# A change to a kernel

A Trainium2 kernel in Tile for eight cores. Each change is traced through the code before it is run; then its result is given, and at the end why.

## The inputs

From the reference program:

~~~python
kernel_name = 'mk_prb_d1_jaxref_r8_e9d5bd'
_drawn_inputs = setup_float32
def setup_float32(seed: int=0):
    np.random.seed(seed)
    _w = jnp.asarray
    def _L0_attn_setup():
        import jax, jax.numpy as jnp
        import numpy as np
        EMB, KDIM, B, S = (128, 64, 8, 256)
        key = jax.random.key(0)
        kx, kq, kk, kv1, kv2 = jax.random.split(key, 5)
        def xavier(k, shape):
            fan_in, fan_out = shape
            lim = (6.0 / (fan_in + fan_out)) ** 0.5
            return jax.random.uniform(k, shape, jnp.float32, -lim, lim)
        return {'x': jax.random.normal(kx, (B, S, EMB), jnp.float32), 'w_q': xavier(kq, (EMB, KDIM)), 'w_k': xavier(kk, (EMB, KDIM)), 'w_v1': xavier(kv1, (EMB, KDIM)), 'w_v2': xavier(kv2, (KDIM, EMB))}
    _L0_attn_in = _L0_attn_setup()
    def _L0_ffn_setup():
        import jax, jax.numpy as jnp
        import numpy as np
        E = 16
        H = 128
        F = 256
        TOP_K = 1
        B, S = (2, 128)
        key = jax.random.key(0)
        ks = jax.random.split(key, 7)
        s = 0.02
        return {'hidden_states': jax.random.normal(ks[0], (B, S, H), jnp.float32), 'w_router': jax.random.normal(ks[1], (E, H), jnp.float32) * s, 'gate_up_proj': jax.random.normal(ks[2], (E, H, 2 * F), jnp.float32) * s, 'down_proj': jax.random.normal(ks[3], (E, F, H), jnp.float32) * s, 'w_gate': jax.random.normal(ks[4], (F, H), jnp.float32) * s, 'w_up': jax.random.normal(ks[5], (F, H), jnp.float32) * s, 'w_down': jax.random.normal(ks[6], (H, F), jnp.float32) * s}
    _L0_ffn_in = _L0_ffn_setup()
    _d = {'L0_attn_x': _L0_attn_in['x'], 'L0_attn_w_q': _L0_attn_in['w_q'], 'L0_attn_w_k': _L0_attn_in['w_k'], 'L0_attn_w_v1': _L0_attn_in['w_v1'], 'L0_attn_w_v2': _L0_attn_in['w_v2'], 'L0_ffn_w_router': _L0_ffn_in['w_router'], 'L0_ffn_gate_up_proj': _L0_ffn_in['gate_up_proj'], 'L0_ffn_down_proj': _L0_ffn_in['down_proj'], 'L0_ffn_w_gate': _L0_ffn_in['w_gate'], 'L0_ffn_w_up': _L0_ffn_in['w_up'], 'L0_ffn_w_down': _L0_ffn_in['w_down']}
    _x0 = _d['L0_attn_x']
    _d['L0_attn_x'] = jax.random.normal(jax.random.fold_in(jax.random.key(0), 1), (4, 1024, 128), dtype=_x0.dtype)
    del _x0
    return _d
def setup_float32(seed=0):
    import zlib
    import numpy as np
    out = dict(_drawn_inputs(seed))
    spreads = {}
    factors = {'L0_ffn_w_router': 8.0,
     'L0_ffn_gate_up_proj': 8.0,
     'L0_ffn_down_proj': 8.0,
     'L0_ffn_w_gate': 6.961,
     'L0_ffn_w_up': 6.905,
     'L0_ffn_w_down': 6.879}
    for name, (base, spread) in spreads.items():
        noise = np.random.default_rng([zlib.crc32(name.encode()), seed]).standard_normal(out[name].shape)
        drawn = base * np.exp(spread * noise) if base else spread * noise
        out[name] = jnp.asarray(drawn.astype(out[name].dtype))
    for name, factor in factors.items():
        out[name] = (out[name] * factor).astype(out[name].dtype)
    return out
def setup_inputs():
    return {k: jnp.asarray(v).astype(jnp.bfloat16) for k, v in setup_float32(0).items()}
~~~

## The kernel

This version passes the check below.

~~~python
import concourse.bass as bass
import concourse.tile as tile
from concourse import mybir
from concourse.libnrt import (
    PhysicalAddress,
    get_dma_mask_from_physical,
    logical_to_physical_core_id,
)
F32 = mybir.dt.float32
BF = mybir.dt.bfloat16
I16 = mybir.dt.int16
I32 = mybir.dt.int32
ACT = mybir.ActivationFunctionType
OP = mybir.AluOpType
AX = mybir.AxisListType
NEG = -1.0e30
EPS = 1e-5
MAGIC = 12582912.0
def input_shard_spec():
    return {"L0_attn_x": (("core_a", "core_b"), None, None)}
def kernel(tc, ins, outs):
    nc = tc.nc
    x = ins["L0_attn_x"]
    out = outs[0]
    import contextlib
    with contextlib.ExitStack() as st:
        cst = st.enter_context(tc.sbuf_pool(name="cst", bufs=1))
        wk = st.enter_context(tc.sbuf_pool(name="wk", bufs=1))
        ps = st.enter_context(tc.psum_pool(name="ps", bufs=4))
        ps2 = st.enter_context(tc.psum_pool(name="ps2", bufs=2))
        st.enter_context(
            tc.manual_schedule(
                engines={
                    mybir.EngineType.PE, mybir.EngineType.Activation, mybir.EngineType.DVE,
                    mybir.EngineType.SP, mybir.EngineType.Pool,
                }
            )
        )
        uid = [0]
        def bank(dtype=F32, shape=(128, 512)):
            uid[0] += 1
            return ps.tile(list(shape), dtype, name=f"bk{uid[0]}", tag="bk")
        def busy(dst, n):
            for _ in range(n):
                nc.tensor.matmul(
                    dst.rearrange("p (a b) -> p a b", a=4), ones[:], ones[:].unsqueeze(1).broadcast_to([128, 4, 128]),
                    start=True, stop=True,
                )
        def warm(dst, n):
            for _ in range(n):
                nc.tensor.matmul(dst, ones[:], ones[:], start=True, stop=True)
        def pair(dtype=F32, w=512):
            uid[0] += 1
            return ps2.tile([128, 2, w], dtype, name=f"pr{uid[0]}", tag="pr")
        def sb(name, shape, dtype=BF):
            return wk.tile(list(shape), dtype, name=name)
        xa = sb("xa", [128, 4, 2, 128])
        nc.sync.dma_start(out=xa[:], in_=x[0].rearrange("(j p two) e -> p j two e", two=2, p=128))
        wr = sb("wr", [16, 128])
        nc.scalar.dma_start(out=wr[:], in_=ins["L0_ffn_w_router"][:, :])
        nc.scalar.preload_act_table_set("natural_log_exp_and_others")
        wqkv = sb("wqkv", [128, 3, 64])
        nc.sync.dma_start(out=wqkv[:, 0, :], in_=ins["L0_attn_w_q"][:, :])
        nc.sync.dma_start(out=wqkv[:, 1, :], in_=ins["L0_attn_w_k"][:, :])
        nc.sync.dma_start(out=wqkv[:, 2, :], in_=ins["L0_attn_w_v1"][:, :])
        wv2 = sb("wv2", [64, 128])
        nc.sync.dma_start(out=wv2[:], in_=ins["L0_attn_w_v2"][:, :])
        wsh = sb("wsh", [128, 6, 128])
        nc.sync.dma_start(
            out=wsh[:, 0:2, :], in_=ins["L0_ffn_w_gate"].rearrange("(p c) h -> p c h", c=2)
        )
        nc.sync.dma_start(
            out=wsh[:, 2:4, :], in_=ins["L0_ffn_w_up"].rearrange("(p c) h -> p c h", c=2)
        )
        wdn = sb("wdn", [128, 256])
        nc.sync.dma_start(out=wdn[:], in_=ins["L0_ffn_w_down"][:, :])
        W = sb("W", [128, 16, 768])
        nc.sync.dma_start(
            out=W[:, :, 0:512], in_=ins["L0_ffn_gate_up_proj"].rearrange("e h f -> h e f")
        )
        nc.sync.dma_start(
            out=W[:, :, 512:768].rearrange("p e (c h) -> p e c h", c=2),
            in_=ins["L0_ffn_down_proj"].rearrange("e (p c) h -> p e c h", c=2),
        )
        hv = nc.vector.partition_id() % 2
        ha = nc.scalar.partition_id() % 2
        hp = nc.gpsimd.partition_id() % 2
        def mk(name, shape, dtype, fill):
            t = cst.tile(list(shape), dtype, name=name)
            nc.gpsimd.memset(t[:], fill)
            return t
        ones = mk("ones", [128, 128], BF, 1.0)
        idb = cst.tile([128, 128], BF, name="idb")
        nc.gpsimd.affine_select(idb[:], ones[:], [[-1, 128]], OP.is_equal, 0.0, base=0, channel_multiplier=1)
        cen = cst.tile([128, 128], BF, name="cen")
        nc.gpsimd.memset(cen[:], -1.0 / 128)
        nc.gpsimd.affine_select(cen[:], cen[:], [[-1, 128]], OP.not_equal, 127.0 / 128, base=0, channel_multiplier=1)
        eps = mk("eps", [128, 1], F32, EPS)
        one1 = mk("one1", [128, 1], F32, 1.0)
        rst = mk("rst", [128, 4, 16], F32, 1.0)
        nc.gpsimd.memset(rst[:, :, 0:1], 0.0)
        lt = cst.tile([128, 128], BF, name="lt")
        nc.gpsimd.affine_select(lt[:], ones[:], [[1, 128]], OP.is_gt, 0.0, base=0, channel_multiplier=-1)
        base8 = cst.tile([128, 4, 16], BF, name="base8")
        nc.gpsimd.iota(base8[:], [[0, 4], [8, 16]], base=0, channel_multiplier=0, allow_small_or_imprecise_dtypes=True)
        npc = cst.tile([128, 1], F32, name="npc")
        nc.gpsimd.iota(npc[0:64, :], [[0, 1]], base=0, channel_multiplier=-1, allow_small_or_imprecise_dtypes=True)
        nc.gpsimd.iota(npc[64:128, :], [[0, 1]], base=-1024, channel_multiplier=-1, allow_small_or_imprecise_dtypes=True)
        zer = mk("zer", [128, 128], BF, 0.0)
        mm = cst.tile([128, 2, 128], BF, name="mm")
        nc.gpsimd.affine_select(mm[:, 0, :], zer[:], [[-1, 128]], OP.is_gt, NEG, base=0, channel_multiplier=1)
        nc.gpsimd.affine_select(mm[:, 1, :], zer[:], [[-1, 128]], OP.is_ge, NEG, base=0, channel_multiplier=1)
        mo = cst.tile([128, 128], BF, name="mo")
        nc.gpsimd.tensor_copy(mo[:], mm[:, bass.ds(hp, 1), :].rearrange("p o k -> p (o k)"))
        iot = cst.tile([128, 16, 64], I16, name="iot")
        nc.gpsimd.iota(iot[:], [[1024, 16], [1, 64]], base=0, channel_multiplier=0)
        vaug = cst.tile([128, 8, 129], BF, name="vaug")
        nc.gpsimd.memset(vaug[:, :, 128:129], 1.0)
        onesf = mk("onesf", [128, 128], F32, 1.0)
        idf = cst.tile([128, 128], F32, name="idf")
        nc.gpsimd.affine_select(idf[:], onesf[:], [[-1, 128]], OP.is_equal, 0.0, base=0, channel_multiplier=1)
        io2 = cst.tile([128, 896], I16, name="io2")
        nc.gpsimd.iota(io2[:], [[1, 896]], base=0, channel_multiplier=0)
        npo = cst.tile([128, 7], F32, name="npo")
        nc.gpsimd.iota(npo[:], [[-128, 7]], base=0, channel_multiplier=-1, allow_small_or_imprecise_dtypes=True)
        av = pair()
        busy(av[:, 1, :], 4)
        wm = av[:, 1, 0:128]
        t_wr = bank(BF, (128, 1024))
        nc.tensor.transpose(t_wr[:, 0:16], wr[:], idb[0:16, 0:16])
        xo = sb("xo", [128, 4, 128])
        xt = sb("xt", [128, 4, 128])
        nc.vector.tensor_copy(xo[:], xa[:, :, bass.ds(hv, 1), :].rearrange("p j o e -> p j (o e)"))
        nc.scalar.copy(xt[:], xa[:, :, bass.ds(1 - ha, 1), :].rearrange("p j o e -> p j (o e)"))
        srcs = (xo, xt)
        def two(name, shape, dtype=F32):
            return [sb(f"{name}{u}", shape, dtype) for u in range(2)]
        bs, dd, d2, m2, sv, var, lnv, rs, nmr = (
            two(n, [128, 4, 6] if n == "bs" else [128, 4])
            for n in ("bs", "dd", "d2", "m2", "sv", "var", "lnv", "rs", "nmr")
        )
        xs = two("xs", [128, 4, 128], BF)
        xn = xs[0]
        xnT = two("xnT", [128, 4, 128], BF)
        def bn(u, j):
            nc.vector.bn_stats(bs[u][:, j, :], srcs[u][:, j, :])
        def stat(u, k):
            b = bs[u]
            if k == 0:
                nc.vector.tensor_sub(dd[u][:], b[:, :, 1], b[:, :, 4])
                nc.vector.tensor_add(sv[u][:], b[:, :, 2], b[:, :, 5])
            elif k == 1:
                nc.vector.scalar_tensor_tensor(d2[u][:], dd[u][:], 0.25, dd[u][:], OP.mult, OP.mult)
            elif k == 2:
                nc.vector.scalar_tensor_tensor(var[u][:], sv[u][:], 1.0 / 128, d2[u][:], OP.mult, OP.add)
                nc.vector.tensor_add(m2[u][:], b[:, :, 1], b[:, :, 4])
            else:
                nc.vector.scalar_tensor_tensor(nmr[u][:], m2[u][:], -0.5, rs[u][:], OP.mult, OP.mult)
        def rsq(u):
            nc.scalar.activation(lnv[u][:], var[u][:], ACT.Ln, bias=eps[:])
            nc.scalar.activation(rs[u][:], lnv[u][:], ACT.Exp, scale=-0.5)
        def norm(eng, u, j):
            eng.tensor_scalar(
                xs[u][:, j, :], srcs[u][:, j, :], rs[u][:, j : j + 1], nmr[u][:, j : j + 1], OP.mult, OP.add
            )
        def transp(u):
            t_n = bank(BF, (128, 1024))
            for j in range(4):
                nc.tensor.transpose(t_n[:, j * 128 : (j + 1) * 128], xs[u][:, j, :], idb[:])
                if u == 0:
                    warm(wm, 2)
            nc.scalar.copy(xnT[u][:], t_n[:, 0:512].rearrange("p (a b) -> p a b", a=4))
        bn(0, 0)
        bn(0, 1)
        wr0 = sb("wr0", [128, 16])
        nc.vector.tensor_copy(wr0[:], t_wr[:, 0:16])
        t_x = bank(BF, (128, 1024))
        for j in range(4):
            nc.tensor.transpose(t_x[:, j * 128 : (j + 1) * 128], xo[:, j, :], idb[:])
        xrT = sb("xrT", [128, 512])
        nc.scalar.copy(xrT[:], t_x[:, 0:512])
        wcp = bank()
        nc.tensor.matmul(wcp[:, 0:16], cen[:], wr0[:], start=True, stop=True)
        wrT = sb("wrT", [128, 32])
        warm(wm, 2)
        bn(0, 2)
        bn(0, 3)
        nc.vector.tensor_copy(wrT[:, 0:16], wcp[:, 0:16])
        stat(0, 0)
        nc.vector.tensor_sub(wrT[:, 16:32], wcp[:, 0:16], wrT[:, 0:16])
        stat(0, 1)
        bn(1, 0)
        stat(0, 2)
        t_qkv = bank(BF, (128, 1024))
        for i in range(3):
            nc.tensor.transpose(t_qkv[0:64, i * 128 : (i + 1) * 128], wqkv[:, i, :], idb[:])
        wT = sb("wT", [64, 3, 128])
        nc.scalar.copy(wT[:], t_qkv[0:64, 0:384].rearrange("p (a b) -> p a b", a=3))
        rsq(0)
        for j in (1, 2, 3):
            bn(1, j)
        lg = bank()
        for j in range(4):
            for i in range(2):
                nc.tensor.matmul(
                    lg[:, j * 16 : j * 16 + 16], xrT[:, j * 128 : (j + 1) * 128], wrT[:, 16 * i : 16 * i + 16],
                    start=(i == 0), stop=(i == 1),
                )
        l = lg[:, 0:64].rearrange("p (j e) -> p j e", j=4)
        warm(wm, 2)
        nc.tensor.matmul(av[:, 0, 0:128], wT[:, 0, :], wT[:, 1, :], start=True, stop=True)
        nc.tensor.matmul(av[:, 0, 128:256], wT[:, 2, :], wv2[:], start=True, stop=True)
        A = sb("A", [128, 128])
        nc.scalar.mul(A[:], av[:, 0, 0:128], 0.125)
        t_s = pair(BF, 1024)
        for i in range(4):
            nc.tensor.transpose(t_s[:, 0, i * 128 : (i + 1) * 128], wsh[:, i, :], idb[:])
        wshT = sb("wshT", [128, 4, 128])
        nc.scalar.copy(wshT[:], t_s[:, 0, 0:512].rearrange("p (a b) -> p a b", a=4))
        av2 = bank()
        wm = av2[:, 0:128]
        warm(wm, 6)
        stat(1, 0)
        stat(0, 3)
        stat(1, 1)
        norm(nc.vector, 0, 0)
        stat(1, 2)
        rsq(1)
        for j in (1, 2, 3):
            norm(nc.vector, 0, j)
        xoT = xnT[0][:].rearrange("p a b -> p (a b)")
        mx = sb("mx", [128, 4], F32)
        oh0 = sb("oh0", [128, 4, 16], F32)
        cum = sb("cum", [128, 64], F32)
        oh = sb("oh", [128, 4, 16], BF)
        Wv = sb("Wv", [128, 128])
        nc.scalar.copy(Wv[:], av[:, 0, 128:256])
        sg = sb("sg", [128, 4], F32)
        sc = sb("sc", [128, 4], F32)
        nc.vector.reduce_max(mx[:], l, axis=AX.X)
        nc.vector.tensor_mul(sg[:], mx[:], rs[0][:])
        nc.scalar.activation(sg[:], sg[:], ACT.Exp, scale=-1.0)
        transp(0)
        warm(wm, 6)
        stat(1, 3)
        for j in (2, 3):
            norm(nc.gpsimd, 1, j)
        xof = sb("xof", [128, 4, 128], F32)
        nc.gpsimd.tensor_copy(xof[:], xo[:])
        nc.vector.tensor_tensor(oh0[:], l, mx[:].unsqueeze(2).broadcast_to([128, 4, 16]), OP.is_ge)
        norm(nc.vector, 1, 0)
        nc.vector.tensor_tensor_scan(
            cum[:], rst[:].rearrange("p j e -> p (j e)"), oh0[:].rearrange("p j e -> p (j e)"), 0.0, OP.mult, OP.add
        )
        norm(nc.vector, 1, 1)
        nc.vector.tensor_scalar(sg[:], sg[:], 1.0, None, OP.add)
        ohf = oh[:].rearrange("p j e -> p (j e)")
        nc.vector.scalar_tensor_tensor(
            ohf, cum[:], 1.0, oh0[:].rearrange("p j e -> p (j e)"), OP.is_equal, OP.mult
        )
        nc.vector.reciprocal(sc[:], sg[:])
        qp = bank()
        nc.tensor.matmul(qp[:], A[:], xoT, start=True, stop=True)
        qA = sb("qA", [128, 512])
        nc.scalar.copy(qA[:], qp[:])
        rk = bank()
        b8f = base8[:].rearrange("p j e -> p (j e)")
        nc.tensor.matmul(rk[:, 0:64], ones[:], b8f, start=True, stop=False)
        nc.tensor.matmul(rk[:, 0:64], lt[:], ohf, start=False, stop=False)
        for s_ in (1, 2, 3):
            nc.tensor.matmul(rk[:, 16 * s_ : 64], ones[:], ohf[:, 0 : 64 - 16 * s_], start=False, stop=False)
        for j in range(4):
            nc.tensor.matmul(rk[:, 64:80], ones[:], ohf[:, 16 * j : 16 * j + 16], start=False, stop=(j == 3))
        transp(1)
        cmx = sb("cmx", [1, 1], I32)
        cnt = sb("cnt", [128, 16], F32)
        t4 = sb("t4", [128, 4, 16], F32)
        pos = sb("pos", [128, 4], F32)
        phl = sb("phl", [128, 2, 4])
        nc.vector.tensor_mul(t4[:], rk[:, 0:64].rearrange("p (j e) -> p j e", j=4), oh[:])
        nc.vector.reduce_sum(pos[:], t4[:], axis=AX.X)
        nc.scalar.copy(cnt[:], rk[:, 64:80])
        masks = (mm[:, 1, :], mo[:])
        nm = [sb(f"nm{j}", [128, 1], F32) for j in range(4)]
        Dm = [sb(f"Dm{j}", [128, 128]) for j in range(4)]
        P = [sb(f"P{j}", [128, 1024]) for j in range(4)]
        iof = iot[:].rearrange("p e s -> p (e s)")
        def mkP(eng, j):
            eng.tensor_scalar(P[j][:], iof, pos[:, j : j + 1], sc[:, j : j + 1], OP.is_equal, OP.mult)
        def values(u):
            vp = bank()
            for i in range(4):
                nc.tensor.matmul(vp[:, i * 128 : (i + 1) * 128], xnT[u][:, i, :], Wv[:], start=True, stop=True)
            nc.scalar.copy(vaug[:, 4 * u : 4 * u + 4, 0:128], vp[:].rearrange("p (a b) -> p a b", a=4))
        def stile(j):
            if j < 2:
                return bank()[:, 0 : 256 * (j + 1)].rearrange("p (u n) -> p u n", u=2)
            return pair()[:, :, 0 : 128 * (j + 1)]
        def score(j):
            n = 128 * (j + 1)
            sp = stile(j)
            one = j < 2
            for u in range(2):
                nc.tensor.matmul(
                    sp[:, u, 0:n], qA[:, j * 128 : (j + 1) * 128],
                    xnT[u][:, 0 : j + 1, :].rearrange("p a b -> p (a b)"),
                    start=(u == 0 or not one), stop=False,
                )
                nc.tensor.matmul(
                    sp[:, u, n - 128 : n], idb[:], masks[u], start=False, stop=(u == 1 or not one)
                )
            return sp
        def row_max(j, sp):
            nc.vector.reduce_max(nm[j][:], sp, axis=AX.XY)
            nc.vector.tensor_scalar(Dm[j][:], idb[:], nm[j][:], -1.0, OP.mult, OP.mult)
        PA = [sb(f"PA{j}", [128, 2, j + 1, 128]) for j in range(4)]
        def prob(j):
            n = 128 * (j + 1)
            sp = stile(j)
            one = j < 2
            for u in range(2):
                for i in range(j + 1):
                    nc.tensor.matmul(
                        sp[:, u, i * 128 : (i + 1) * 128], xnT[u][:, i, :], qA[:, j * 128 : (j + 1) * 128],
                        start=(i == 0 and (u == 0 or not one)), stop=False,
                    )
                nc.tensor.matmul(sp[:, u, j * 128 : n], masks[u], idb[:], start=False, stop=False)
            for u in range(2):
                nc.tensor.matmul(
                    sp[:, u, 0:n].rearrange("p (i q) -> p i q", q=128), ones[:],
                    Dm[j][:].unsqueeze(1).broadcast_to([128, j + 1, 128]),
                    start=False, stop=(u == 1 or not one),
                )
            nc.scalar.activation(PA[j][:].rearrange("p u i q -> p u (i q)"), sp, ACT.Exp)
        res = sb("res", [128, 4, 128], F32)
        ri = sb("ri", [128, 4], F32)
        def attend(j, op_):
            for i in range(j + 1):
                for u in range(2):
                    nc.tensor.matmul(
                        op_, PA[j][:, u, i, :], vaug[:, 4 * u + i, :],
                        start=(i == 0 and u == 0), stop=(i == j and u == 1),
                    )
        def attend_out(j, op_):
            nc.vector.reciprocal(ri[:, j : j + 1], op_[:, 128:129])
            nc.vector.scalar_tensor_tensor(res[:, j, :], op_[:, 0:128], ri[:, j : j + 1], xof[:, j, :], OP.mult, OP.add)
        sh = sb("sh", [128, 2, 2, 512])
        shp = []
        for c in range(2):
            shp.append(pair())
            for q in range(2):
                nc.tensor.matmul(shp[c][:, q, :], wshT[:, 2 * q + c, :], xoT, start=True, stop=True)
        s0 = score(0)
        nc.gpsimd.tensor_copy(phl[:, 0, :], pos[:])
        nc.gpsimd.tensor_sub(phl[:, 1, :], pos[:], phl[:, 0, :])
        mkP(nc.gpsimd, 3)
        mkP(nc.vector, 0)
        row_max(0, s0)
        nc.vector.reduce_max(cmx[:], rk[0:1, 64:80], axis=AX.X)
        s1 = score(1)
        nc.scalar.copy(sh[:, :, 0, :], shp[0][:])
        pr = bank()
        for j in range(4):
            for q in range(2):
                nc.tensor.matmul(
                    pr[:, j * 128 : (j + 1) * 128], phl[:, q, j : j + 1].broadcast_to([128, 128]), idb[:],
                    start=(q == 0), stop=(q == 1),
                )
        prs = sb("prs", [128, 512], I16)
        nc.scalar.activation(prs[:], pr[:], ACT.Identity, bias=npc[:])
        row_max(1, s1)
        prob(0)
        nc.scalar.copy(sh[:, :, 1, :], shp[1][:])
        mkP(nc.vector, 1)
        s2 = score(2)
        row_max(2, s2)
        prob(1)
        mkP(nc.vector, 2)
        s3 = score(3)
        row_max(3, s3)
        values(0)
        values(1)
        t_d = bank(BF, (128, 1024))
        wdv = wdn[:].rearrange("p (f c) -> p c f", c=2)
        for c in range(2):
            nc.tensor.transpose(t_d[:, c * 128 : (c + 1) * 128], wdv[:, c, :], idb[:])
        wdT = sb("wdT", [128, 2, 128])
        nc.scalar.copy(wdT[:], t_d[:, 0:256].rearrange("p (a b) -> p a b", a=2))
        HOT = [mybir.EngineType.PE, mybir.EngineType.Activation, mybir.EngineType.Pool]
        cv = nc.values_load(
            cmx[0:1, 0:1], engines=HOT, min_val=0, max_val=512,
            skip_runtime_bounds_check_because="a count of at most 512 tokens",
        )
        with tc.If(cv > 64, preferred_fallthrough_block=False):
            G = nc.gpsimd
            tA = sb("tA", [128, 16], F32)
            o128 = sb("o128", [128, 16], F32)
            exc = sb("exc", [128, 17], F32)
            ex2 = sb("ex2", [128, 16], F32)
            be = sb("be", [128, 16], F32)
            Do = sb("Do", [128, 16], F32)
            G.memset(exc[:], 0.0)
            G.tensor_scalar(tA[:], cnt[:], 1.0 / 128, -65.0 / 128 - 0.49609375, OP.mult, OP.add)
            G.tensor_scalar(tA[:], tA[:], 0.0, MAGIC, OP.max, OP.add)
            G.tensor_scalar(tA[:], tA[:], MAGIC - 1.0, None, OP.subtract)
            G.tensor_scalar(o128[:], cnt[:], 64.5, 128.0, OP.is_ge, OP.mult)
            G.tensor_mul(o128[:], o128[:], tA[:])
            a, b = o128, ex2
            for d in (1, 2, 4, 8):
                G.tensor_copy(b[:, 0:d], a[:, 0:d])
                G.tensor_add(b[:, d:16], a[:, d:16], a[:, 0 : 16 - d])
                a, b = b, a
            G.tensor_copy(exc[:, 1:17], a[:])
            G.tensor_scalar(be[:], base8[:, 0, :], 128.0, None, OP.mult)
            G.tensor_sub(Do[:], exc[:, 0:16], be[:])
            t5 = sb("t5", [128, 4, 16], F32)
            t6 = sb("t6", [128, 4, 8], F32)
            sD = sb("sD", [128, 4], F32)
            sE = sb("sE", [128, 4], F32)
            po = sb("po", [128, 4], F32)
            mpo = sb("mpo", [128, 4], F32)
            msc = sb("msc", [128, 4], F32)
            def sum16(dst, src):
                G.tensor_add(t6[:], src[:, :, 0:8], src[:, :, 8:16])
                G.tensor_add(t6[:, :, 0:4], t6[:, :, 0:4], t6[:, :, 4:8])
                G.tensor_add(t6[:, :, 0:2], t6[:, :, 0:2], t6[:, :, 2:4])
                G.tensor_add(dst.unsqueeze(2), t6[:, :, 0:1], t6[:, :, 1:2])
            G.tensor_mul(t5[:], oh[:], be[:].unsqueeze(1).broadcast_to([128, 4, 16]))
            sum16(sE[:], t5)
            G.tensor_sub(sE[:], pos[:], sE[:])
            G.tensor_scalar(sE[:], sE[:], 63.5, None, OP.is_ge)
            G.tensor_mul(t5[:], oh[:], Do[:].unsqueeze(1).broadcast_to([128, 4, 16]))
            sum16(sD[:], t5)
            G.tensor_add(po[:], pos[:], sD[:])
            G.tensor_scalar(po[:], po[:], 63.0, None, OP.subtract)
            G.tensor_mul(po[:], po[:], sE[:])
            G.tensor_scalar(po[:], po[:], 1.0, None, OP.subtract)
            G.tensor_scalar(mpo[:], po[:], -1.0, None, OP.mult)
            so_ = sb("so_", [128, 4], F32)
            G.tensor_mul(so_[:], mx[:], rs[0][:])
            nc.scalar.activation(so_[:], so_[:], ACT.Exp, scale=-1.0)
            nc.scalar.activation(so_[:], so_[:], ACT.Ln, bias=one1[:])
            nc.scalar.activation(so_[:], so_[:], ACT.Exp, scale=-1.0)
            G.tensor_scalar(msc[:], so_[:], -1.0, None, OP.mult)
            lt16 = sb("lt16", [1, 7, 16], F32)
            eki = sb("eki", [1, 8], I32)
            for k in range(7):
                G.tensor_scalar(lt16[:, k, :], exc[0:1, 1:17], 128.0 * k, None, OP.is_le)
            for d in (8, 4, 2, 1):
                G.tensor_add(lt16[:, :, 0:d], lt16[:, :, 0:d], lt16[:, :, d : 2 * d])
            G.tensor_scalar(eki[:, 0:7].unsqueeze(2), lt16[:, :, 0:1], 15.0, None, OP.min)
            G.tensor_copy(eki[:, 7:8], exc[0:1, 16:17])
            pr = bank()
            for j in range(4):
                nc.tensor.matmul(
                    pr[:, j * 128 : (j + 1) * 128], po[:, j : j + 1].broadcast_to([128, 128]), idf[:],
                    start=True, stop=True,
                )
            pro = sb("pro", [128, 512], F32)
            nc.scalar.copy(pro[:], pr[:])
            def blocks(k0, k1):
                n = k1 - k0
                ab = sb(f"ab{k0}", [128, 896])
                Po = [sb(f"Po{k0}{j}", [128, 128 * n]) for j in range(4)]
                for j in range(4):
                    nc.scalar.activation(
                        ab[:, 0 : 128 * n], io2[:, 128 * k0 : 128 * k1], ACT.Abs, bias=mpo[:, j : j + 1]
                    )
                    nc.scalar.activation(
                        Po[j][:], ab[:, 0 : 128 * n], ACT.Relu, bias=so_[:, j : j + 1], scale=msc[:, j : j + 1]
                    )
                PTo = sb(f"PTo{k0}", [128, n, 512])
                for k in range(n):
                    nc.scalar.activation(ab[:, 0:512], pro[:], ACT.Abs, bias=npo[:, k0 + k : k0 + k + 1])
                    nc.scalar.activation(PTo[:, k, :], ab[:, 0:512], ACT.Relu, bias=one1[:], scale=-1.0)
                xgo = sb(f"xgo{k0}", [128, 128 * n])
                for lo in range(0, 128 * n, 512):
                    hi = min(lo + 512, 128 * n)
                    gp = bank()
                    for j in range(4):
                        nc.tensor.matmul(
                            gp[:, 0 : hi - lo], xn[:, j, :], Po[j][:, lo:hi], start=(j == 0), stop=(j == 3)
                        )
                    nc.scalar.copy(xgo[:, lo:hi], gp[:, 0 : hi - lo])
                yo = sb(f"yo{k0}", [128, n, 128])
                ho = sb(f"ho{k0}", [128, n, 2, 128])
                so = sb(f"so{k0}", [128, n, 2, 128], F32)
                uo = sb(f"uo{k0}", [128, n, 2, 128], F32)
                for k in range(n):
                    rv = nc.tensor.value_load(eki[0:1, k0 + k : k0 + k + 1], min_val=0, max_val=15)
                    we = W[:, bass.ds(rv, 1), :].rearrange("p o f -> p (o f)")
                    gu = bank()
                    for c in range(2):
                        for q in range(2):
                            nc.tensor.matmul(
                                gu[:, (2 * q + c) * 128 : (2 * q + c + 1) * 128],
                                we[:, 256 * q + c : 256 * q + 256 : 2],
                                xgo[:, 128 * k : 128 * k + 128], start=True, stop=True,
                            )
                    gu4 = gu[:].rearrange("p (q c s) -> p q c s", q=2, c=2)
                    nc.scalar.activation(so[:, k], gu4[:, 0], ACT.Silu)
                    nc.scalar.copy(uo[:, k], gu4[:, 1])
                    G.tensor_mul(ho[:, k], so[:, k], uo[:, k])
                    yk = bank()
                    for c in range(2):
                        nc.tensor.matmul(
                            yk[:, 0:128], ho[:, k, c, :], we[:, 512 + 128 * c : 640 + 128 * c],
                            start=(c == 0), stop=(c == 1),
                        )
                    nc.scalar.copy(yo[:, k, :], yk[:, 0:128])
                ad = sb(f"ad{k0}", [128, 4, 128], F32)
                for j in range(4):
                    ao = bank()
                    for k in range(n):
                        nc.tensor.matmul(
                            ao[:, 0:128], PTo[:, k, j * 128 : (j + 1) * 128], yo[:, k, :],
                            start=(k == 0), stop=(k == n - 1),
                        )
                    nc.scalar.copy(ad[:, j, :], ao[:, 0:128])
                G.tensor_add(xof[:], xof[:], ad[:])
            nc.scalar.preload_act_table_set("silu_and_others")
            blocks(0, 2)
            nb = nc.values_load(eki[0:1, 7:8], engines=HOT, min_val=0, max_val=896)
            with tc.If(nb > 256):
                blocks(2, 7)
            nc.scalar.preload_act_table_set("natural_log_exp_and_others")
        prob(2)
        prob(3)
        nc.scalar.preload_act_table_set("silu_and_others")
        PT = sb("PT", [128, 8, 512])
        for g in (7, 6, 5):
            nc.gpsimd.tensor_scalar(PT[:, g, :], prs[:], 2048.0 * g, None, OP.is_equal)
        gat = [wk.tile([128, 4, 2, 128], BF, name=f"gat{j}") for j in range(4)]
        for j in range(4):
            nc.gpsimd.memset(gat[j][:], 0.0)
        xg = sb("xg", [128, 1024])
        def mkPT(a, b):
            for g in range(a, b):
                nc.vector.tensor_scalar(PT[:, g, :], prs[:], 2048.0 * g, None, OP.is_equal)
        mkPT(0, 5)
        def gather(h_):
            g_ = bank()
            for j in range(4):
                nc.tensor.matmul(
                    g_[:], xn[:, j, :], P[j][:, 512 * h_ : 512 * h_ + 512], start=(j == 0), stop=(j == 3)
                )
            nc.vector.tensor_copy(xg[:, 512 * h_ : 512 * h_ + 512], g_[:])
        gather(0)
        gather(1)
        hsh = sb("hsh", [128, 2, 512])
        hA = sb("hA", [128, 2, 2, 512])
        sst = sb("sst", [128, 2, 512])
        pending = []
        def gate_up(h_, c):
            gu = [bank(), bank()]
            for q in range(2):
                for e in range(8 * h_, 8 * h_ + 8):
                    nc.tensor.matmul(
                        gu[q][:, 64 * (e % 8) : 64 * (e % 8) + 64], W[:, e, 256 * q + c : 256 * q + 256 : 2],
                        xg[:, 64 * e : 64 * e + 64], start=True, stop=True,
                    )
            tmp = sb(f"ast{h_}{c}", [128, 512])
            nc.scalar.activation(tmp[:], gu[0][:], ACT.Silu)
            return tmp, gu[1]
        def glu(h_, c, t):
            nc.vector.tensor_mul(hA[:, c, h_, :], t[0][:], t[1][:])
        def shared_glu(c):
            nc.scalar.activation(sst[:, c, :], sh[:, 0, c, :], ACT.Silu)
            nc.vector.tensor_mul(hsh[:, c, :], sst[:, c, :], sh[:, 1, c, :])
        shared_glu(0)
        glu(0, 0, gate_up(0, 0))
        pt_ = pair()
        ops = [pt_[:, 0, 0:129], pt_[:, 0, 129:258], pt_[:, 0, 258:387], pt_[:, 1, 0:129]]
        attend(0, ops[0])
        attend(1, ops[1])
        shared_glu(1)
        glu(0, 1, gate_up(0, 1))
        glu(1, 0, gate_up(1, 0))
        attend(2, ops[2])
        glu(1, 1, gate_up(1, 1))
        attend(3, ops[3])
        for j in range(4):
            attend_out(j, ops[j])
        fin = [sb(f"fin{j}", [128, 128]) for j in range(4)]
        y = []
        def expert_down(g0, g1, copy):
            ya = bank()
            yt = sb(f"y{g0}", [128, g1 - g0, 128])
            for g in range(g0, g1):
                for c in range(2):
                    for i in range(2):
                        e = 2 * g + i
                        nc.tensor.matmul(
                            ya[64 * i : 64 * i + 64, (g - g0) * 128 : (g - g0 + 1) * 128],
                            hA[:, c, e // 8, 64 * (e % 8) : 64 * (e % 8) + 64],
                            W[:, e, 512 + 128 * c : 640 + 128 * c],
                            start=(c == 0), stop=(c == 1),
                        )
            copy(yt[:], ya[:, 0 : 128 * (g1 - g0)].rearrange("p (a b) -> p a b", b=128))
            y.extend(yt[:, i, :] for i in range(g1 - g0))
        expert_down(0, 4, nc.scalar.copy)
        ap_ = pair()
        acc = [ap_[:, 0, 0:128], ap_[:, 1, 0:128], bank()[:, 0:128], bank()[:, 0:128]]
        for j in range(4):
            for c in range(2):
                nc.tensor.matmul(
                    acc[j], hsh[:, c, j * 128 : (j + 1) * 128], wdT[:, c, :], start=(c == 0), stop=False
                )
        for j in (2, 3, 0, 1):
            for g in range(4):
                nc.tensor.matmul(acc[j], PT[:, g, j * 128 : (j + 1) * 128], y[g], start=False, stop=False)
        expert_down(4, 6, nc.scalar.copy)
        expert_down(6, 8, nc.vector.tensor_copy)
        for j in (2, 3, 0, 1):
            for g in range(4, 8):
                nc.tensor.matmul(
                    acc[j], PT[:, g, j * 128 : (j + 1) * 128], y[g], start=False, stop=(g == 7)
                )
        for j in (2, 3, 0, 1):
            nc.vector.tensor_add(fin[j][:], acc[j], res[:, j, :])
        with tc.collective(replica_groups=[list(range(8))], shared_outs=[g_[:] for g_ in gat], sems=4) as cc:
            recv = cc.sems
            for arm in tc.SwitchCoreId([mybir.EngineType.Pool]):
                lg_ = arm.logical
                rank = lg_ % 8
                base = lg_ - rank
                n4 = arm.node_id_4
                pt = logical_to_physical_core_id(base, n4, trn_type="TRN2")
                def mask_to0(r):
                    src = logical_to_physical_core_id(base + r, n4, trn_type="TRN2")
                    return get_dma_mask_from_physical(src, pt)
                tgt = PhysicalAddress.from_phys(pt)
                m = mask_to0(rank)
                for j in (2, 3, 0, 1):
                    cc.remote_dma(
                        gat[j][:, rank // 2, rank % 2, :], fin[j][:],
                        remote_sem=recv[j], pid=tgt.pnc, routing_id=tgt.rid, dma_engine_mask=m,
                    )
                if rank == 0:
                    tot = sum(bin(mask_to0(r)).count("1") for r in range(8))
                    for j in (2, 3, 0, 1):
                        cc.wait_inc(recv[j], tot, acquire=[gat[j][:]])
        ov = out.rearrange("b (j p two) e -> p b j (two e)", two=2, p=128)
        for j in (2, 3, 0, 1):
            (nc.sync if j % 2 == 0 else nc.scalar).dma_start(
                out=ov[:, :, j], in_=gat[j][:].rearrange("p b t e -> p b (t e)")
            )
~~~

## The check

Each version is built for the chip and then run in the instruction-level simulator with its race detector on. The run must end, and the outputs must be finite and agree with the reference within bounds. A version can fail by a data race, a semaphore race, a deadlock, NaN or inf, wrong values, a read of memory that it has not written, or a refusal by the build. The simulator fills memory that was never written with NaN and refuses most reads of bytes that still belong to an earlier tile. Tile gives a tile its slot at its first write; tiles of one tag take their slots in the order in which the code first writes them, while other ready work may be reordered; a deadlock over slots is found when the kernel is built.

## Change 1, to the kernel above

~~~diff
--- before.py
+++ after.py
@@ -85,6 +85,9 @@
         hv = nc.vector.partition_id() % 2
         ha = nc.scalar.partition_id() % 2
         hp = nc.gpsimd.partition_id() % 2
+        gat = [wk.tile([128, 4, 2, 128], BF, name=f"gat{j}") for j in range(4)]
+        for j in range(4):
+            nc.vector.memset(gat[j][:], 0.0)
         def mk(name, shape, dtype, fill):
             t = cst.tile(list(shape), dtype, name=name)
             nc.gpsimd.memset(t[:], fill)
@@ -245,8 +248,6 @@
         stat(1, 3)
         for j in (2, 3):
             norm(nc.gpsimd, 1, j)
-        xof = sb("xof", [128, 4, 128], F32)
-        nc.gpsimd.tensor_copy(xof[:], xo[:])
         nc.vector.tensor_tensor(oh0[:], l, mx[:].unsqueeze(2).broadcast_to([128, 4, 16]), OP.is_ge)
         norm(nc.vector, 1, 0)
         nc.vector.tensor_tensor_scan(
@@ -311,8 +312,9 @@
                 )
             return sp
         def row_max(j, sp):
-            nc.vector.reduce_max(nm[j][:], sp, axis=AX.XY)
-            nc.vector.tensor_scalar(Dm[j][:], idb[:], nm[j][:], -1.0, OP.mult, OP.mult)
+            nc.vector.reduce_max(nm[j][:], sp, axis=AX.XY, negate=True)
+        def diag(j):
+            nc.vector.tensor_scalar(Dm[j][:], idb[:], nm[j][:], None, OP.mult)
         PA = [sb(f"PA{j}", [128, 2, j + 1, 128]) for j in range(4)]
         def prob(j):
             n = 128 * (j + 1)
@@ -332,7 +334,6 @@
                     start=False, stop=(u == 1 or not one),
                 )
             nc.scalar.activation(PA[j][:].rearrange("p u i q -> p u (i q)"), sp, ACT.Exp)
-        res = sb("res", [128, 4, 128], F32)
         ri = sb("ri", [128, 4], F32)
         def attend(j, op_):
             for i in range(j + 1):
@@ -341,24 +342,30 @@
                         op_, PA[j][:, u, i, :], vaug[:, 4 * u + i, :],
                         start=(i == 0 and u == 0), stop=(i == j and u == 1),
                     )
-        def attend_out(j, op_):
-            nc.vector.reciprocal(ri[:, j : j + 1], op_[:, 128:129])
-            nc.vector.scalar_tensor_tensor(res[:, j, :], op_[:, 0:128], ri[:, j : j + 1], xof[:, j, :], OP.mult, OP.add)
-        sh = sb("sh", [128, 2, 2, 512])
-        shp = []
-        for c in range(2):
-            shp.append(pair())
+        sh = sb("sh", [128, 2, 1, 512])
+        def shared(c):
+            b_ = [bank(), bank()]
             for q in range(2):
-                nc.tensor.matmul(shp[c][:, q, :], wshT[:, 2 * q + c, :], xoT, start=True, stop=True)
-        s0 = score(0)
+                nc.tensor.matmul(b_[q][:], wshT[:, 2 * q + c, :], xoT, start=True, stop=True)
+            return b_
+        sh0 = shared(0)
         nc.gpsimd.tensor_copy(phl[:, 0, :], pos[:])
         nc.gpsimd.tensor_sub(phl[:, 1, :], pos[:], phl[:, 0, :])
         mkP(nc.gpsimd, 3)
         mkP(nc.vector, 0)
+        s0 = score(0)
         row_max(0, s0)
+        for q in range(2):
+            nc.scalar.copy(sh[:, q, 0, :], sh0[q][:])
         nc.vector.reduce_max(cmx[:], rk[0:1, 64:80], axis=AX.X)
+        diag(0)
+        values(0)
         s1 = score(1)
-        nc.scalar.copy(sh[:, :, 0, :], shp[0][:])
+        row_max(1, s1)
+        values(1)
+        s2 = score(2)
+        s3 = score(3)
+        prob(0)
         pr = bank()
         for j in range(4):
             for q in range(2):
@@ -368,24 +375,16 @@
                 )
         prs = sb("prs", [128, 512], I16)
         nc.scalar.activation(prs[:], pr[:], ACT.Identity, bias=npc[:])
-        row_max(1, s1)
-        prob(0)
-        nc.scalar.copy(sh[:, :, 1, :], shp[1][:])
-        mkP(nc.vector, 1)
-        s2 = score(2)
+        diag(1)
         row_max(2, s2)
         prob(1)
+        diag(2)
+        row_max(3, s3)
+        Pq = sb("Pq", [128, 2, 512])
+        nc.scalar.activation(Pq[:], s3, ACT.Exp, bias=nm[3][:])
+        prob(2)
+        mkP(nc.vector, 1)
         mkP(nc.vector, 2)
-        s3 = score(3)
-        row_max(3, s3)
-        values(0)
-        values(1)
-        t_d = bank(BF, (128, 1024))
-        wdv = wdn[:].rearrange("p (f c) -> p c f", c=2)
-        for c in range(2):
-            nc.tensor.transpose(t_d[:, c * 128 : (c + 1) * 128], wdv[:, c, :], idb[:])
-        wdT = sb("wdT", [128, 2, 128])
-        nc.scalar.copy(wdT[:], t_d[:, 0:256].rearrange("p (a b) -> p a b", a=2))
         HOT = [mybir.EngineType.PE, mybir.EngineType.Activation, mybir.EngineType.Pool]
         cv = nc.values_load(
             cmx[0:1, 0:1], engines=HOT, min_val=0, max_val=512,
@@ -399,6 +398,8 @@
             ex2 = sb("ex2", [128, 16], F32)
             be = sb("be", [128, 16], F32)
             Do = sb("Do", [128, 16], F32)
+            xof = sb("xof", [128, 4, 128], F32)
+            G.tensor_copy(xof[:], xo[:])
             G.memset(exc[:], 0.0)
             G.tensor_scalar(tA[:], cnt[:], 1.0 / 128, -65.0 / 128 - 0.49609375, OP.mult, OP.add)
             G.tensor_scalar(tA[:], tA[:], 0.0, MAGIC, OP.max, OP.add)
@@ -518,26 +519,22 @@
                         )
                     nc.scalar.copy(ad[:, j, :], ao[:, 0:128])
                 G.tensor_add(xof[:], xof[:], ad[:])
+                G.tensor_copy(xo[:], xof[:])
             nc.scalar.preload_act_table_set("silu_and_others")
             blocks(0, 2)
             nb = nc.values_load(eki[0:1, 7:8], engines=HOT, min_val=0, max_val=896)
             with tc.If(nb > 256):
                 blocks(2, 7)
             nc.scalar.preload_act_table_set("natural_log_exp_and_others")
-        prob(2)
-        prob(3)
         nc.scalar.preload_act_table_set("silu_and_others")
         PT = sb("PT", [128, 8, 512])
-        for g in (7, 6, 5):
+        for g in (3, 4, 5, 6, 7):
             nc.gpsimd.tensor_scalar(PT[:, g, :], prs[:], 2048.0 * g, None, OP.is_equal)
-        gat = [wk.tile([128, 4, 2, 128], BF, name=f"gat{j}") for j in range(4)]
-        for j in range(4):
-            nc.gpsimd.memset(gat[j][:], 0.0)
         xg = sb("xg", [128, 1024])
         def mkPT(a, b):
             for g in range(a, b):
                 nc.vector.tensor_scalar(PT[:, g, :], prs[:], 2048.0 * g, None, OP.is_equal)
-        mkPT(0, 5)
+        mkPT(0, 3)
         def gather(h_):
             g_ = bank()
             for j in range(4):
@@ -564,23 +561,27 @@
             return tmp, gu[1]
         def glu(h_, c, t):
             nc.vector.tensor_mul(hA[:, c, h_, :], t[0][:], t[1][:])
-        def shared_glu(c):
-            nc.scalar.activation(sst[:, c, :], sh[:, 0, c, :], ACT.Silu)
-            nc.vector.tensor_mul(hsh[:, c, :], sst[:, c, :], sh[:, 1, c, :])
-        shared_glu(0)
-        glu(0, 0, gate_up(0, 0))
+        nc.scalar.activation(sst[:, 0, :], sh[:, 0, 0, :], ACT.Silu)
+        g00 = gate_up(0, 0)
+        nc.vector.tensor_mul(hsh[:, 0, :], sst[:, 0, :], sh[:, 1, 0, :])
+        glu(0, 0, g00)
+        glu(0, 1, gate_up(0, 1))
+        sh1 = shared(1)
+        nc.scalar.activation(sst[:, 1, :], sh1[0][:], ACT.Silu)
+        nc.vector.tensor_mul(hsh[:, 1, :], sst[:, 1, :], sh1[1][:])
+        glu(1, 0, gate_up(1, 0))
+        t_d = bank(BF, (128, 1024))
+        wdv = wdn[:].rearrange("p (f c) -> p c f", c=2)
+        for c in range(2):
+            nc.tensor.transpose(t_d[:, c * 128 : (c + 1) * 128], wdv[:, c, :], idb[:])
+        wdT = sb("wdT", [128, 2, 128])
+        nc.scalar.copy(wdT[:], t_d[:, 0:256].rearrange("p (a b) -> p a b", a=2))
         pt_ = pair()
         ops = [pt_[:, 0, 0:129], pt_[:, 0, 129:258], pt_[:, 0, 258:387], pt_[:, 1, 0:129]]
         attend(0, ops[0])
         attend(1, ops[1])
-        shared_glu(1)
-        glu(0, 1, gate_up(0, 1))
-        glu(1, 0, gate_up(1, 0))
         attend(2, ops[2])
         glu(1, 1, gate_up(1, 1))
-        attend(3, ops[3])
-        for j in range(4):
-            attend_out(j, ops[j])
         fin = [sb(f"fin{j}", [128, 128]) for j in range(4)]
         y = []
         def expert_down(g0, g1, copy):
@@ -599,25 +600,38 @@
             copy(yt[:], ya[:, 0 : 128 * (g1 - g0)].rearrange("p (a b) -> p a b", b=128))
             y.extend(yt[:, i, :] for i in range(g1 - g0))
         expert_down(0, 4, nc.scalar.copy)
+        t3 = bank(BF, (128, 1024))
+        for u in range(2):
+            for i in range(4):
+                nc.tensor.transpose(
+                    t3[:, (4 * u + i) * 128 : (4 * u + i + 1) * 128], Pq[:, u, i * 128 : (i + 1) * 128], idb[:]
+                )
+        nc.scalar.copy(PA[3][:].rearrange("p u i q -> p (u i q)"), t3[:])
         ap_ = pair()
         acc = [ap_[:, 0, 0:128], ap_[:, 1, 0:128], bank()[:, 0:128], bank()[:, 0:128]]
-        for j in range(4):
+        for j in (2, 0, 1, 3):
+            nc.tensor.matmul(acc[j], idb[:], xo[:, j, :], start=True, stop=False)
             for c in range(2):
                 nc.tensor.matmul(
-                    acc[j], hsh[:, c, j * 128 : (j + 1) * 128], wdT[:, c, :], start=(c == 0), stop=False
-                )
-        for j in (2, 3, 0, 1):
+                    acc[j], hsh[:, c, j * 128 : (j + 1) * 128], wdT[:, c, :], start=False, stop=False
+                )
+        for j in (2, 0, 1, 3):
             for g in range(4):
                 nc.tensor.matmul(acc[j], PT[:, g, j * 128 : (j + 1) * 128], y[g], start=False, stop=False)
         expert_down(4, 6, nc.scalar.copy)
         expert_down(6, 8, nc.vector.tensor_copy)
-        for j in (2, 3, 0, 1):
+        attend(3, ops[3])
+        nc.vector.reciprocal(ri[:, 0:3].unsqueeze(2), pt_[:, 0, 0:387].rearrange("p (j w) -> p j w", w=129)[:, :, 128:129])
+        nc.vector.reciprocal(ri[:, 3:4], ops[3][:, 128:129])
+        for j in (2, 0, 1, 3):
             for g in range(4, 8):
                 nc.tensor.matmul(
                     acc[j], PT[:, g, j * 128 : (j + 1) * 128], y[g], start=False, stop=(g == 7)
                 )
-        for j in (2, 3, 0, 1):
-            nc.vector.tensor_add(fin[j][:], acc[j], res[:, j, :])
+        for j in (2, 0, 1, 3):
+            nc.vector.scalar_tensor_tensor(
+                fin[j][:], ops[j][:, 0:128], ri[:, j : j + 1], acc[j], OP.mult, OP.add
+            )
         with tc.collective(replica_groups=[list(range(8))], shared_outs=[g_[:] for g_ in gat], sems=4) as cc:
             recv = cc.sems
             for arm in tc.SwitchCoreId([mybir.EngineType.Pool]):
@@ -631,17 +645,17 @@
                     return get_dma_mask_from_physical(src, pt)
                 tgt = PhysicalAddress.from_phys(pt)
                 m = mask_to0(rank)
-                for j in (2, 3, 0, 1):
+                for j in (2, 0, 1, 3):
                     cc.remote_dma(
                         gat[j][:, rank // 2, rank % 2, :], fin[j][:],
                         remote_sem=recv[j], pid=tgt.pnc, routing_id=tgt.rid, dma_engine_mask=m,
                     )
                 if rank == 0:
                     tot = sum(bin(mask_to0(r)).count("1") for r in range(8))
-                    for j in (2, 3, 0, 1):
+                    for j in (2, 0, 1, 3):
                         cc.wait_inc(recv[j], tot, acquire=[gat[j][:]])
         ov = out.rearrange("b (j p two) e -> p b j (two e)", two=2, p=128)
-        for j in (2, 3, 0, 1):
+        for j in (2, 0, 1, 3):
             (nc.sync if j % 2 == 0 else nc.scalar).dma_start(
                 out=ov[:, :, j], in_=gat[j][:].rearrange("p b t e -> p b (t e)")
             )
~~~

### Trace

1. The diff, in order.
   - `gat` tiles and their memsets move to the start, from Pool to DVE.
   - `xof` goes from the common path to inside the `If`. `xo` is now rewritten at the end of `blocks`.
   - `row_max` writes a negated max, and `diag` builds `Dm`.
   - `res` and `attend_out` are removed. `sh` shrinks to `[128, 2, 1, 512]`, and `shared(c)` uses two `bk` banks in place of a pair.
   - The score/prob order changes. Row tile 3 becomes `Pq`, transposed later through `t3` into `PA[3]`.
   - PT is split 3..7 on Pool and 0..2 on DVE.
   - The second shared half and `wdT` come later.
   - `acc` starts with an identity matmul of `xo`. `fin` becomes one `scalar_tensor_tensor` of `ops[j]` and `acc[j]`.
   - The send, wait and output order becomes 2, 0, 1, 3.

2. `gat`. `nc.vector.memset(gat[j][:], 0.0)` fills all of `[128, 4, 2, 128]` before anything else uses it. Could a remote write reach rank 0 before that memset? `shared_outs=[g_[:] for g_ in gat]` still names all four tiles, so the collective carries the dependency on their last writer, now DVE. Rank 0 waits per `recv[j]` for `tot`, and each rank sends once per j. The order of j changes in sends and waits alike, and each j keeps its own semaphore, so the counts stay as they were.

3. `xof` and `xo`. Inside the `If`, `G.tensor_copy(xof[:], xo[:])` writes it before `G.tensor_add(xof[:], xof[:], ad[:])`. The nested `blocks(2, 7)` lies in the same outer `If`, so it reads a written tile. `G.tensor_copy(xo[:], xof[:])` goes from F32 to bf16, both in SBUF, legal on Pool. On the path with the `If` not taken, `xo` keeps the input. Does any later reader want the old `xo`? `gather` reads `xn = xs[0]`, and `norm` and `t_x` are earlier. The only later reader is the identity matmul, which wants the updated one.

4. The softmax sign. Before, `Dm = idb * nm * -1`. Now `nm` is already `-max` and `Dm = idb * nm`, the same matrix. For tile 3, `Exp(s3 + nm[3])` has queries on partitions, because `qA` is the stationary operand of `score`. `Pq[q, u, k]` takes a `[128,1]` bias per query. The eight transposes put keys on partitions, block `4 * u + i`. `PA[3]` is `[128, 2, 4, 128]`, so its flat index is `(4u+i)*128+q`, the same. `t3` holds 1024 bf16 = 2048 bytes, one bank. Each transpose writes 128 elements from an even start, and a PE transpose of 2-byte elements never accumulates, so flag clearing by later ones costs nothing.

5. Pair slots, two of them. `av` is last read by the `Wv` copy and `t_s` by the `wshT` copy, both before the scores. `s2` and `s3` take the two. `prob(2)` then needs a slot. `row_max(2, s2)` was written before `prob(1)`, and its DVE predecessors do not wait for `prob(2)`. `pt_` can take the slot of `s3`, whose readers are `row_max(3)` and the `Pq` Exp, and `ap_` that of `prob(2)`, read by its Exp. No reader stands behind its own waiter.

6. Single banks, four of them. After `rk` and the bank of `transp(1)`, last read by the `xnT[1]` copy, come `sh0[0]`, `sh0[1]` and `s0`: with `rk`, four live. `values(0)` needs one. ACT issues the two `sh` copies before the `values(0)` copy, and DVE issues `row_max(0, s0)` and the `cmx` read of `rk` without needing `values(0)`. Then `s1`, `values(1)`, `prob(0)`, `pr` and `prob(1)` each have a reader that precedes the next need on its queue.

   Later, `g00` holds two banks and `gate_up(0, 1)` two more. `shared(1)` needs the banks of `g00`, freed by its Silu and by `glu(0, 0, g00)`, both issued earlier. `gate_up(1, 0)` likewise waits on `glu(0, 1, ...)`. `t_d`, `gate_up(1, 1)`, `ya` and `t3` follow. At the end `acc[2]` and `acc[3]` keep two banks, and `expert_down(4, 6)` and `expert_down(6, 8)` use the other two. No cycle appears.

7. Coverage of the moved pieces. `P[0]`, `P[1]` and `P[2]` come from DVE and `P[3]` from Pool, all written above the `If`. PT indices 3, 4, 5, 6, 7 and 0, 1, 2 cover 0..7. `sh[:, 0, 0, :]` and `sh[:, 1, 0, :]` are both filled by the loop over q. The second half multiplies `sst` in SBUF by `sh1[1]` in PSUM: one PSUM input. `wdT` is written before the first `acc` matmul.

8. Accumulation in `acc`. `idb` times `xo[:, j, :]` with `start=True` gives the residual, then `hsh` and PT terms add with `start=False`. The four `acc` regions are in four different banks, so one start does not clear another. In `pt_`, attends 0, 1 and 2 share bank 0, but each group is complete before the next starts. A later `first_mm` clears bits, not data, as the Trainium skill's "PSUM — Partial Sum Buffer" states. `attend(3)` has bank 1.

9. The reciprocals. `pt_[:, 0, 0:387]` as 3 by 129, column 128, is `[128, 3, 1]`, matching `ri[:, 0:3].unsqueeze(2)`. One PSUM input each.

10. The new final instruction:
    `nc.vector.scalar_tensor_tensor(fin[j][:], ops[j][:, 0:128], ri[:, j : j + 1], acc[j], OP.mult, OP.add)`.
    Where do its tensors lie? `ops[j]` is a slice of `pt_ = pair()`, from `ps2`, which is PSUM. `acc[j]` is a slice of `ap_` or of `bank()`, also PSUM. `ri` is a pointer scalar in SBUF. Is a VectorE instruction allowed two PSUM tensors? The Trainium skill's "PSUM — Partial Sum Buffer" says at most one tensor input may come from PSUM, and that a second is read as zeros with no error on the chip. Pointer scalars are outside the count, but these are two full tensors.

    The old lines kept to the rule: `attend_out` took `op_` with `xof` in SBUF, and the old `fin` add took `acc[j]` with `res` in SBUF. Removing `res` removed the SBUF side. All four j values break the rule, on every core and schedule. Were it to run on silicon, `fin` would be only the attention term, without residual and experts.

11. Weighing. Slots, masks, shapes and semaphores close. The fault of step 10 is certain and sits in an operand rule that can be seen from the memory spaces when the instruction is built. The forecast is therefore a refusal by the build at `fin`. Wrong values are the second possibility, if nothing checks the rule and the second operand is modelled as zeros. A pass needs both the build and the simulator to ignore it.

Verdict before the run: the build refuses it (chance of passing: 22 in 100).

### Result

The version was refused by the build.

~~~text
AssertionError: scalar_tensor_tensor: in0 and in1 cannot both be in PSUM; an instruction reads at most one non-scalar input from PSUM (copy one to SBUF first)
~~~

## Trying a fix

Step 10 found this fault: in the message, in0 is `ops[j][:, 0:128]` and in1 is `acc[j]`, both PSUM. One must reach SBUF first. Scaling `ops[j]` into `res` can precede the last `acc` matmuls. No other printed Vector instruction has two PSUM tensors.

~~~diff
--- before.py
+++ after.py
@@ -624,4 +624,7 @@
         nc.vector.reciprocal(ri[:, 0:3].unsqueeze(2), pt_[:, 0, 0:387].rearrange("p (j w) -> p j w", w=129)[:, :, 128:129])
         nc.vector.reciprocal(ri[:, 3:4], ops[3][:, 128:129])
+        res = sb("res", [128, 4, 128], F32)
+        for j in (2, 0, 1, 3):
+            nc.vector.tensor_scalar(res[:, j, :], ops[j][:, 0:128], ri[:, j : j + 1], None, OP.mult)
         for j in (2, 0, 1, 3):
             for g in range(4, 8):
@@ -630,7 +633,5 @@
                 )
         for j in (2, 0, 1, 3):
-            nc.vector.scalar_tensor_tensor(
-                fin[j][:], ops[j][:, 0:128], ri[:, j : j + 1], acc[j], OP.mult, OP.add
-            )
+            nc.vector.tensor_add(fin[j][:], acc[j], res[:, j, :])
         with tc.collective(replica_groups=[list(range(8))], shared_outs=[g_[:] for g_ in gat], sems=4) as cc:
             recv = cc.sems
~~~

Each new instruction has one PSUM tensor, and the residual stays in `acc`. `res` takes 2048 bytes per partition; the change had freed 2048 from `res` and 2048 from `sh` and added 2048 for `Pq`, so these three again total what they did before. No PSUM slot is added, and `ops` is read after `attend(3)`. The remaining risk is a fault that the refusal hid: a slot deadlock, a race around the early `gat` fill, or values. The recount finds none. Chance of passing: 85 in 100.

The patched version passed the check.

The run confirms that with `res` in SBUF the kernel builds, ends without a reported race or deadlock, and matches the reference within bounds; it was not run on a chip. The patch cures the fault. It gives up the change's single final instruction per row tile and its removal of `res`: the separate `tensor_add` and 2048 bytes per partition return, and four `tensor_scalar` instructions are added. The residual seed in `acc`, the late transpose of `Pq` and the new order stay.

## Why change 1 failed

The rule is the one on the Trainium skill's PSUM page: one VectorE instruction takes at most one tensor input from PSUM, and a `[128, 1]` pointer scalar does not count. The original kernel kept one side in SBUF: `attend_out` read `op_` with `xof` and wrote `res`, and then `tensor_add` read `acc[j]` with `res`. The fused instruction left no SBUF tensor between the two accumulators.

On a chip. The build refuses this version, so no program exists and nothing reaches a chip.

The trace in hindsight. Step 10 decided it, and it holds: it traced both full tensors to PSUM pools and left the pointer scalar out of the count. The refusal settles the doubt in step 11 whether anything checks the rule. The build stopped at the operands, so the slot orders of steps 5 and 6 and the races were not run in the failing version. The patched version passes with the same slot order, the same moved `gat` memsets, the same `xo` update and the same identity seed of `acc`, which supports steps 2, 3, 5, 6 and 8 in the simulator. The `xo` update runs only where a count exceeds 64; no printed line shows that this happened, so for that path of step 3 the pass may say nothing about values. Step 2 relies on how the collective orders `shared_outs` after the memset, which the printed lines do not spell out.

To carry over. When a change adds or alters a VectorE instruction, as where it fuses a scale-and-add and drops the SBUF intermediate, trace each full tensor input of that instruction to its pool and check that at most one comes from PSUM.
